# Attention inner loop on the tensor engine: scores, row-max jobs and value matmuls split by head pair and interleaved

A Trainium2 kernel in raw Bass, reviewed for correctness before it was run.

## The reference

~~~python
import numpy as np
import jax
import jax.numpy as jnp
def _softmax(x, axis=-1):
    return jax.nn.softmax(x, axis=axis)
def _gelu(x):
    return jax.nn.gelu(x, approximate=True)
def _silu(x):
    return jax.nn.silu(x)
def _sigmoid(x):
    return jax.nn.sigmoid(x)
def _layernorm(x, axis=-1, eps=1e-05):
    m = jnp.mean(x, axis=axis, keepdims=True)
    v = jnp.var(x, axis=axis, keepdims=True)
    return (x - m) / jnp.sqrt(v + eps)
def _scatter_add(tgt, idx, src, axis=0):
    return tgt.at[idx].add(src)
def _segment_sum(src, seg, n):
    return jax.ops.segment_sum(src, seg, n)
kernel_name = 'mk_seq_postln_d2_jaxref_r8_15b184'
def setup_inputs(seed: int=0):
    np.random.seed(seed)
    _w = jnp.asarray
    def _L0_attn_setup():
        import jax, jax.numpy as jnp
        import numpy as np
        B, T, D, H = (1, 512, 128, 16)
        DK = D // H
        SCALE = 1.0 / float(np.sqrt(DK))
        NEG = -1000000000.0
        key = jax.random.key(seed)
        k1, k2, k3 = jax.random.split(key, 3)
        x = jax.random.normal(k1, (B, T, D), dtype=jnp.float32)
        Wqkv = jax.random.normal(k2, (3 * D, D), dtype=jnp.float32) * 0.02
        Wout = jax.random.normal(k3, (D, D), dtype=jnp.float32) * 0.02
        return {'x': x, 'Wqkv': Wqkv, 'Wout': Wout}
    _L0_attn_in = _L0_attn_setup()
    def _L0_ffn_setup():
        import jax, jax.numpy as jnp
        import numpy as np
        B, S, D, F, E, K = (2, 256, 128, 256, 8, 2)
        key = jax.random.key(seed)
        ks = jax.random.split(key, 5)
        scale = 0.02
        return {'x': jax.random.normal(ks[0], (B, S, D), dtype=jnp.float32), 'Wg': jax.random.normal(ks[1], (E, D), dtype=jnp.float32) * scale, 'W1': jax.random.normal(ks[2], (E, F, D), dtype=jnp.float32) * scale, 'W2': jax.random.normal(ks[3], (E, F, D), dtype=jnp.float32) * scale, 'W3': jax.random.normal(ks[4], (E, D, F), dtype=jnp.float32) * scale}
    _L0_ffn_in = _L0_ffn_setup()
    def _L1_attn_setup():
        import jax, jax.numpy as jnp
        import numpy as np
        DIM = 128
        NUM_HEADS = 16
        HEAD_DIM = DIM // NUM_HEADS
        def _rope_tables(seq_len, dim, dtype):
            inv_freq = 1.0 / 10000.0 ** (jnp.arange(0, dim, 2, dtype=jnp.float32) / dim)
            t = jnp.arange(seq_len, dtype=jnp.float32)
            freqs = jnp.outer(t, inv_freq)
            return (jnp.cos(freqs).astype(dtype), jnp.sin(freqs).astype(dtype))
        def _apply_rope(x, cos_emb, sin_emb):
            x1 = x[..., 0::2]
            x2 = x[..., 1::2]
            return jnp.concatenate((x1 * cos_emb - x2 * sin_emb, x1 * sin_emb + x2 * cos_emb), axis=-1)
        key = jax.random.key(seed)
        k_x, k_qkv, k_out, k_b = jax.random.split(key, 4)
        B, S, D = (2, 256, DIM)
        x = jax.random.normal(k_x, (B, S, D), dtype=jnp.float32)
        w_qkv = jax.random.normal(k_qkv, (3 * D, D), dtype=jnp.float32) * (1.0 / np.sqrt(D))
        w_out = jax.random.normal(k_out, (D, D), dtype=jnp.float32) * (1.0 / np.sqrt(D))
        b_out = jax.random.normal(k_b, (D,), dtype=jnp.float32) * 0.01
        return {'x': x, 'w_qkv': w_qkv, 'w_out': w_out, 'b_out': b_out}
    _L1_attn_in = _L1_attn_setup()
    def _L1_ffn_setup():
        import jax, jax.numpy as jnp
        import numpy as np
        key = jax.random.key(seed)
        ks = jax.random.split(key, 6)
        B, L, D, E = (4, 256, 128, 4)
        H = 4 * D
        x = jax.random.normal(ks[0], (B, L, D), dtype=jnp.float32)
        rW1 = jax.random.normal(ks[1], (D, 2 * D), dtype=jnp.float32) * (2.0 / D) ** 0.5
        rb1 = jnp.zeros((2 * D,), dtype=jnp.float32)
        rW2 = jax.random.normal(ks[2], (2 * D, E), dtype=jnp.float32) * (2.0 / (2 * D)) ** 0.5
        rb2 = jnp.zeros((E,), dtype=jnp.float32)
        We1 = jax.random.normal(ks[3], (E, D, H), dtype=jnp.float32) * (2.0 / D) ** 0.5
        be1 = jnp.zeros((E, H), dtype=jnp.float32)
        We2 = jax.random.normal(ks[4], (E, H, D), dtype=jnp.float32) * (2.0 / H) ** 0.5
        be2 = jnp.zeros((E, D), dtype=jnp.float32)
        return {'x': x, 'rW1': rW1, 'rb1': rb1, 'rW2': rW2, 'rb2': rb2, 'We1': We1, 'be1': be1, 'We2': We2, 'be2': be2}
    _L1_ffn_in = _L1_ffn_setup()
    _d = {'L0_attn_x': _L0_attn_in['x'], 'L0_attn_Wqkv': _L0_attn_in['Wqkv'], 'L0_attn_Wout': _L0_attn_in['Wout'], 'L0_ffn_Wg': _L0_ffn_in['Wg'], 'L0_ffn_W1': _L0_ffn_in['W1'], 'L0_ffn_W2': _L0_ffn_in['W2'], 'L0_ffn_W3': _L0_ffn_in['W3'], 'L1_attn_w_qkv': _L1_attn_in['w_qkv'], 'L1_attn_w_out': _L1_attn_in['w_out'], 'L1_attn_b_out': _L1_attn_in['b_out'], 'L1_ffn_rW1': _L1_ffn_in['rW1'], 'L1_ffn_rb1': _L1_ffn_in['rb1'], 'L1_ffn_rW2': _L1_ffn_in['rW2'], 'L1_ffn_rb2': _L1_ffn_in['rb2'], 'L1_ffn_We1': _L1_ffn_in['We1'], 'L1_ffn_be1': _L1_ffn_in['be1'], 'L1_ffn_We2': _L1_ffn_in['We2'], 'L1_ffn_be2': _L1_ffn_in['be2']}
    _x0 = _d['L0_attn_x']
    _d['L0_attn_x'] = jax.random.normal(jax.random.fold_in(jax.random.key(seed), 1), (4, 1024, 128), dtype=_x0.dtype)
    del _x0
    return _d
def reference(L0_attn_x, L0_attn_Wqkv, L0_attn_Wout, L0_ffn_Wg, L0_ffn_W1, L0_ffn_W2, L0_ffn_W3, L1_attn_w_qkv, L1_attn_w_out, L1_attn_b_out, L1_ffn_rW1, L1_ffn_rb1, L1_ffn_rW2, L1_ffn_rb2, L1_ffn_We1, L1_ffn_be1, L1_ffn_We2, L1_ffn_be2):
    def _L0_attn_ref(x, Wqkv, Wout):
        import jax, jax.numpy as jnp
        import numpy as np
        B, T, D, H = (1, 512, 128, 16)
        DK = D // H
        SCALE = 1.0 / float(np.sqrt(DK))
        NEG = -1000000000.0
        b, t, d = x.shape
        qkv = jnp.einsum('btd,ed->bte', x, Wqkv)
        qkv = qkv.reshape(b, t, 3, H, DK).transpose(2, 0, 3, 1, 4)
        q, k, v = (qkv[0], qkv[1], qkv[2])
        scores = jnp.einsum('bhtd,bhsd->bhts', q, k) * SCALE
        scores = jnp.clip(scores, -10.0, 10.0)
        mask = jnp.triu(jnp.full((t, t), NEG, dtype=scores.dtype), k=1)
        scores = scores + mask[None, None, :, :]
        attn = jax.nn.softmax(scores, axis=-1)
        out = jnp.einsum('bhts,bhsd->bhtd', attn, v)
        out = out.transpose(0, 2, 1, 3).reshape(b, t, d)
        return jnp.einsum('btd,ed->bte', out, Wout)
    def _L0_ffn_ref(x, Wg, W1, W2, W3):
        import jax, jax.numpy as jnp
        import numpy as np
        B, S, D, F, E, K = (2, 256, 128, 256, 8, 2)
        k = K
        scores = jnp.einsum('bsd,ed->bse', x, Wg)
        topk_scores, topk_idx = jax.lax.top_k(scores, k)
        topk_probs = jax.nn.softmax(topk_scores, axis=-1)
        h1 = jnp.einsum('bsd,efd->bsef', x, W1)
        h2 = jnp.einsum('bsd,efd->bsef', x, W2)
        hidden = jax.nn.silu(h1) * h2
        expert_out = jnp.einsum('bsef,edf->bsed', hidden, W3)
        onehot = jax.nn.one_hot(topk_idx, scores.shape[-1], dtype=x.dtype)
        gating = jnp.einsum('bsk,bske->bse', topk_probs, onehot)
        return jnp.einsum('bse,bsed->bsd', gating, expert_out)
    def _L1_attn_ref(x, w_qkv, w_out, b_out):
        import jax, jax.numpy as jnp
        import numpy as np
        DIM = 128
        NUM_HEADS = 16
        HEAD_DIM = DIM // NUM_HEADS
        def _rope_tables(seq_len, dim, dtype):
            inv_freq = 1.0 / 10000.0 ** (jnp.arange(0, dim, 2, dtype=jnp.float32) / dim)
            t = jnp.arange(seq_len, dtype=jnp.float32)
            freqs = jnp.outer(t, inv_freq)
            return (jnp.cos(freqs).astype(dtype), jnp.sin(freqs).astype(dtype))
        def _apply_rope(x, cos_emb, sin_emb):
            x1 = x[..., 0::2]
            x2 = x[..., 1::2]
            return jnp.concatenate((x1 * cos_emb - x2 * sin_emb, x1 * sin_emb + x2 * cos_emb), axis=-1)
        B, S, D = x.shape
        H, hd = (NUM_HEADS, HEAD_DIM)
        qkv = jnp.einsum('bsd,ed->bse', x, w_qkv)
        q, k, v = jnp.split(qkv, 3, axis=-1)
        q, k, v = (t.reshape(B, S, H, hd).transpose(0, 2, 1, 3) for t in (q, k, v))
        cos_emb, sin_emb = _rope_tables(S, hd, x.dtype)
        q = _apply_rope(q, cos_emb, sin_emb)
        k = _apply_rope(k, cos_emb, sin_emb)
        scores = jnp.einsum('bhqd,bhkd->bhqk', q, k) / jnp.sqrt(jnp.asarray(hd, x.dtype))
        attn = jax.nn.softmax(scores, axis=-1)
        out = jnp.einsum('bhqk,bhkd->bhqd', attn, v)
        out = out.transpose(0, 2, 1, 3).reshape(B, S, D)
        return jnp.einsum('bsd,ed->bse', out, w_out) + b_out
    def _L1_ffn_ref(x, rW1, rb1, rW2, rb2, We1, be1, We2, be2):
        import jax, jax.numpy as jnp
        import numpy as np
        E = We1.shape[0]
        top_k = min(2, E)
        rh = jax.nn.gelu(x @ rW1 + rb1, approximate=False)
        router_logits = rh @ rW2 + rb2
        router_probs = jax.nn.softmax(router_logits, axis=-1)
        expert_weights, expert_indices = jax.lax.top_k(router_probs, top_k)
        one_hot = jax.nn.one_hot(expert_indices, E, dtype=x.dtype)
        token_mask = one_hot.sum(axis=2)
        combine_w = (one_hot * expert_weights[..., None]).sum(axis=2)
        out = jnp.zeros_like(x)
        for e in range(E):
            xi = x * token_mask[..., e:e + 1]
            h = jax.nn.gelu(xi @ We1[e] + be1[e], approximate=False)
            yo = h @ We2[e] + be2[e]
            out = out + yo * combine_w[..., e:e + 1]
        return out
    x = L0_attn_x
    x = _layernorm(x + _L0_attn_ref(x, L0_attn_Wqkv, L0_attn_Wout), axis=-1)
    x = _layernorm(x + _L0_ffn_ref(x, L0_ffn_Wg, L0_ffn_W1, L0_ffn_W2, L0_ffn_W3), axis=-1)
    x = _layernorm(x + _L1_attn_ref(x, L1_attn_w_qkv, L1_attn_w_out, L1_attn_b_out), axis=-1)
    x = _layernorm(x + _L1_ffn_ref(x, L1_ffn_rW1, L1_ffn_rb1, L1_ffn_rW2, L1_ffn_rb2, L1_ffn_We1, L1_ffn_be1, L1_ffn_We2, L1_ffn_be2), axis=-1)
    return x
_drawn_inputs = setup_inputs
def setup_inputs(seed=0):
    import zlib
    import numpy as np
    out = dict(_drawn_inputs(seed))
    spreads = {'L1_ffn_rb1': (0.0, 0.1),
     'L1_ffn_rb2': (0.0, 0.1),
     'L1_ffn_be1': (0.0, 0.1),
     'L1_ffn_be2': (0.0, 0.1)}
    factors = {'L0_attn_Wqkv': 2.831, 'L0_attn_Wout': 3.474, 'L0_ffn_Wg': 2.697, 'L0_ffn_W1': 2.708}
    for name, (base, spread) in spreads.items():
        noise = np.random.default_rng([zlib.crc32(name.encode()), seed]).standard_normal(out[name].shape)
        drawn = base * np.exp(spread * noise) if base else spread * noise
        out[name] = jnp.asarray(drawn.astype(out[name].dtype))
    for name, factor in factors.items():
        out[name] = (out[name] * factor).astype(out[name].dtype)
    return out
~~~

## The kernel before

This version passed the check below.

Parts that the change does not touch are left out, as marked.

~~~python
from contextlib import ExitStack
import numpy as np
import concourse.bass as bass
from concourse import mybir
ALU = mybir.AluOpType
ACT = mybir.ActivationFunctionType
AXX = mybir.AxisListType.X
F32 = mybir.dt.float32
F32R = mybir.dt.float32r
U32 = mybir.dt.uint32
P = 128
B, T, D, H = 4, 1024, 128, 16
DK = D // H
NTOK = B * T
CH = 512
TPC = CH // P
CPB = T // CH
KT = T // P
NT = NTOK // P
HG = 4
G = H // HG
NG = B * G
SLOT = 32
E0, F0 = 8, 256
E1, F1 = 4, 512
NH = E0 * F0 // P
assert NH == E1 * F1 // P
SCALE = float(DK) ** -0.5
CLIP = 10.0
EPS = 1e-5
NS = 2
NP = 4
AHEAD = 2
MJ = 4
def steps_of(causal):
    out = []
    for qc in range(CPB):
        for kt in range(KT if not causal else (qc + 1) * TPC):
            q0 = max(qc * CH, kt * P) if causal else qc * CH
            out.append([qc, kt, q0, (qc + 1) * CH - q0, False])
        out[-1][4] = True
    return out
class Layer:
    def __init__(self, n, sem):
# ... lines 45 to 47 left out
        self.S = len(self.steps)
        self.rows = 4 * DK if self.causal else 3 * DK + 2
        self.loads = 4 * HG if self.causal else 2 * HG
        assert self.S % NP == 0
        self.last = [s for s, x in enumerate(self.steps) if x[4]]
# ... lines 53 to 56 left out
        self.turn_next = None if self.causal else 12
        self.jobs = 2 if self.causal else 4
        self.stacks_loaded = [sem(f"l{n}_stacks_loaded{p}") for p in range(2)]
        self.v_staged = sem(f"l{n}_v_staged")
        self.scores_ready = sem(f"l{n}_scores_ready")
        self.exp_done = sem(f"l{n}_exp_done")
        self.pv_done = sem(f"l{n}_pv_done")
        self.o_free = sem(f"l{n}_o_free")
        self.o_saved = sem(f"l{n}_o_saved")
# ... lines 66 to 76 left out
    def job_norm_prev(self, i):
        return self.jobs * i - (1 if self.causal else 0)
    def job_turn_here(self, i):
        return self.jobs * i + 1
    def job_norm_0(self, i):
        return self.jobs * i + (0 if self.causal else 2)
    def job_turn_next(self, i):
        return self.jobs * i + 3
    def max_jobs_at(self, s, nxt):
        if self.causal:
            return []
        first = MJ * (s - self.max_step)
        if first < 0:
            return [(0, first + k + MJ * self.S) for k in range(MJ)]
        return [(1, first + k) for k in range(MJ)] if nxt else []
    def around(self, i, s, prev, nxt):
        if s < 0:
            return (i - 1, s + self.S) if prev else None
        if s >= self.S:
            return (i + 1, s - self.S) if nxt else None
        return i, s
class Chain:
# ... lines 99 to 108 left out
def build_program(nc, d, out):
    with ExitStack() as ctx:
        def sb(name, shape, dt=F32):
            return ctx.enter_context(nc.sbuf_tensor(name, shape, dt))
        def sem(name):
            return ctx.enter_context(nc.semaphore(name))
        bank = [ctx.enter_context(nc.psum_tensor(f"bank{i}", [P, CH], F32)) for i in range(4)]
        score = [ctx.enter_context(nc.psum_tensor(f"score{i}", [P, 2, CH], F32)) for i in range(NS)]
        hbank = [score[0][:, 0, :], score[0][:, 1, :], score[1][:, 0, :], score[1][:, 1, :]]
        ident = sb("ident", [P, P])
        tri = sb("tri", [P, P])
# ... lines 120 to 149 left out
        with ExitStack() as overlay:
            def osb(name, shape, dt=F32):
                return overlay.enter_context(nc.sbuf_tensor(name, shape, dt))
            k_st = [osb(f"k_st{p}", [P, T], F32R) for p in range(2)]
            q_st = [osb(f"q_st{p}", [P, T], F32R) for p in range(2)]
            v_st = [osb(f"v_st{p}", [P, KT, HG, SLOT]) for p in range(2)]
            probs = [osb(f"probs{p}", [P, HG, CH]) for p in range(NP)]
            o_sb = osb("o_sb", [P, CH])
# ... lines 158 to 163 left out
        with ExitStack() as overlay:
# ... lines 165 to 185 left out
            with ExitStack() as layer_only:
                rope_a = layer_only.enter_context(nc.sbuf_tensor("rope_a", [P, T], F32))
                rope_b = layer_only.enter_context(nc.sbuf_tensor("rope_b", [P, T], F32))
                rot = [layer_only.enter_context(nc.sbuf_tensor(f"rot{i}", [P, CH], F32)) for i in range(4)]
            with ExitStack() as layer_only:
                rh = layer_only.enter_context(nc.sbuf_tensor("rh", [P, 2, CH], F32))
                we2 = layer_only.enter_context(nc.sbuf_tensor("we2", [P, NH, P], F32))
        q_scr = [nc.dram_tensor(f"q_scr{n}", [B, 2 + n, P, T], F32, kind="Internal").ap() for n in range(2)]
        k_scr = [nc.dram_tensor(f"k_scr{n}", [B, 2 + n, P, T], F32, kind="Internal").ap() for n in range(2)]
# ... lines 195 to 204 left out
        FILLS = 1
# ... lines 206 to 227 left out
                self.ot_ready = sem(f"st{n}_ot_ready")
                self.o_proj = sem(f"st{n}_o_proj")
                self.router_in = sem(f"st{n}_router_in")
                self.gate_pre = sem(f"st{n}_gate_pre")
                self.gate_exp = sem(f"st{n}_gate_exp")
                self.gates = sem(f"st{n}_gates")
                self.gates_turned = sem(f"st{n}_gates_turned")
                self.gate_t = sem(f"st{n}_gate_t")
                self.gbc_ready = sem(f"st{n}_gbc_ready")
                self.gbc_saved = sem(f"st{n}_gbc_saved")
                self.h_ready = sem(f"st{n}_h_ready")
                self.x_upper = sem(f"st{n}_x_upper")
                self.x_lower = sem(f"st{n}_x_lower")
                self.router_h = sem(f"st{n}_router_h")
                self.s_done = sem(f"st{n}_s_done")
                self.hid_ready = sem(f"st{n}_hid_ready")
                self.y_done = sem(f"st{n}_y_done")
                self.y_saved = sem(f"st{n}_y_saved")
                self.y_turned = sem(f"st{n}_y_turned")
                self.stats = sem(f"st{n}_stats")
                self.rstd = sem(f"st{n}_rstd")
                self.stats2 = sem(f"st{n}_stats2")
                self.rstd2 = sem(f"st{n}_rstd2")
                self.norm2 = sem(f"st{n}_norm2")
                self.chain = sem(f"st{n}_chain")
                self.back_chain = sem(f"st{n}_back_chain")
                self.pool_chain = sem(f"st{n}_pool_chain")
                if n == 1:
                    self.u_done = sem("st1_u_done")
                    self.x_kept = sem("st1_x_kept")
                    self.rot_done = sem("st1_rot_done")
                    self.rot_sum = sem("st1_rot_sum")
                    self.qk_ready = sem("st1_qk_ready")
                    self.v_ready = sem("st1_v_ready")
                    self.xt2_turned = sem("st1_xt2_turned")
                    self.xt2_ready = sem("st1_xt2_ready")
                else:
                    self.rh_ready = sem("st2_rh_ready")
        stages = [Stage(n) for n in range(3)]
        block = ctx.enter_context(nc.Block())
        FIRST = [(ident, "ident"), (w_qkv0, "w_qkv0")]
        CONSTS = [(tri, "tri"), (iota8, "iota8"), (w_o[0], "w_o0"), (w_o[1], "w_o1"), (expert_raw, "expert_row")]
        WEIGHTS = [(w_qkv1, "w_qkv1"), (wg, "wg"), (w3, "w3"), (rw1, "rw1"), (rb1, "rb1"), (rw2, "rw2"),
                   (be1, "be1"), (be2, "be2")]
        ALL_CONSTS = 16 * len(CONSTS)
        ALL_W = 16 * (len(WEIGHTS) + 3)
        x_tiles = d["x"].rearrange("(t p) c -> p t c", p=P)
        out_tiles = out.rearrange("(t p) c -> p t c", p=P)
        def bg(i):
            return i // G, i % G
        def o_bank(L, qc):
            return bank[qc] if L.causal else bank[3 * qc]
        def spare_bank(L, qc):
            return bank[3] if L.causal else bank[3 - 3 * qc]
        def pe_max_job(pe, L, i, p, m):
            qt, half, j = m // (HG * 2), m // HG % 2, m % HG
            r = slice(SLOT * j, SLOT * j + 3 * DK)
            pe.wait_ge(L.smax_free, i * L.max_jobs + m + 1)
            nc.tensor.matmul(bank[1 + m % 2][:, :], q_st[p][r, qt * P:(qt + 1) * P],
                             k_st[p][r, half * CH:(half + 1) * CH],
                             start=True, stop=True).then_inc(L.smax_ready, 1)
        def pe_turn(pe, L, i, half, job):
            pe.wait_ge(L.negmax_ready, CPB * i + half + 1)
            pe.wait_ge(L.spare_free, job + 1)
            for t in range(TPC):
                last = nc.tensor.transpose(spare_bank(L, 1 - half)[0:2 * HG, t * P:(t + 1) * P],
                                           negmax2[:, half * TPC + t, :], ident[:, :])
            last.then_inc(L.spare_ready, 1)
        def pe_norm(pe, L, chunk, qc, job):
            pe.wait_ge(L.o_saved, chunk + 1)
            pe.wait_ge(L.spare_free, job + 1)
            for t in range(TPC):
                last = nc.tensor.transpose(spare_bank(L, 1 - qc)[:, t * P:(t + 1) * P],
                                           o_sb[:, t * P:(t + 1) * P], ident[:, :])
            last.then_inc(L.spare_ready, 1)
        def pe_scores(pe, L, i, p, s):
            qc, kt, q0, w, _ = L.steps[s]
            for hp in range(HG // 2):
                pe.wait_ge(L.exp_done, 2 * (i * L.S + s) + hp + 1)
                for a in range(2):
                    r = slice(SLOT * (2 * hp + a), SLOT * (2 * hp + a) + L.rows)
                    last = nc.tensor.matmul(score[hp][:, a, 0:w], k_st[p][r, kt * P:(kt + 1) * P],
                                            q_st[p][r, q0:q0 + w], start=True, stop=True)
                last.then_inc(L.scores_ready, 1)
        def pe_loaded(pe, L, i, p, s):
            if L.causal and s == 0:
                pe.wait_ge(L.stacks_loaded[p], 16 * L.loads * (i // 2 + 1))
            if not L.causal and s in (0, L.S // CPB):
                pe.wait_ge(L.aug_loaded[p][s // (L.S // CPB)], 16 * 2 * (i // 2 + 1))
        def pe_values(pe, L, i, p, s):
            qc, kt, q0, w, last_step = L.steps[s]
            wait_probs(pe, L, i, s, 1)
            if s == 0:
                pe.wait_ge(L.v_staged, i + 1)
            if kt == 0:
                pe.wait_ge(L.o_free, CPB * i + qc + 1)
                if not L.causal:
                    pe.wait_ge(L.spare_free, 1 + turn_job(L, i, qc) + 1)
            for j in range(HG):
                last = nc.tensor.matmul(o_bank(L, qc)[SLOT * j:SLOT * (j + 1), q0 - qc * CH:q0 - qc * CH + w],
                                        v_st[p][:, kt, j, :], probs[s % NP][:, j, 0:w],
                                        start=(kt == 0), stop=last_step, tile_position=(0, SLOT * j))
            last.then_inc(L.pv_done, 1)
        def pe_round(pe, L, i, p, prev, nxt):
            for s in range(L.S):
                ahead = L.around(i, s + AHEAD, prev, nxt)
                if ahead:
                    ap = p if s + AHEAD < L.S else 1 - p
                    pe_loaded(pe, L, ahead[0], ap, ahead[1])
                    pe_scores(pe, L, ahead[0], ap, ahead[1])
                jobs = L.max_jobs_at(s, nxt)
                for k, m in jobs[:MJ // 2]:
                    if m == 0:
                        pe.wait_ge(L.stacks_loaded[1 - p], 16 * L.loads * ((i + 1) // 2 + 1))
                    pe_max_job(pe, L, i + k, (1 - p) if k else p, m)
                pe_values(pe, L, i, p, s)
                for k, m in jobs[MJ // 2:]:
                    pe_max_job(pe, L, i + k, (1 - p) if k else p, m)
                if prev and s == L.norm_prev:
                    pe_norm(pe, L, CPB * i - 1, 1, L.job_norm_prev(i))
                if s == L.turn_here:
                    pe_turn(pe, L, i, 1, L.job_turn_here(i))
                if s == L.norm_0:
                    pe_norm(pe, L, CPB * i, 0, L.job_norm_0(i))
                if nxt and s == L.turn_next:
                    pe_turn(pe, L, i + 1, 0, L.job_turn_next(i))
        def pe_attention(pe, L):
            pe.wait_ge(L.stacks_loaded[0], 16 * L.loads)
            if not L.causal:
                pe.wait_ge(ones_loaded, 16 * 2 * HG)
                for m in range(first_max_jobs(L)):
                    pe_max_job(pe, L, 0, 0, m)
                    if m == L.max_jobs // CPB + MJ - 1:
                        pe_turn(pe, L, 0, 0, 0)
            pe_loaded(pe, L, 0, 0, 0)
            for s in range(AHEAD):
                pe_scores(pe, L, 0, 0, s)
            pe_round(pe, L, 0, 0, False, True)
            with pe.Fori(0, NG // 2 - 1) as u:
                pe_round(pe, L, 2 * u + 1, 1, True, True)
                pe_round(pe, L, 2 * u + 2, 0, True, True)
            pe_round(pe, L, NG - 1, 1, True, False)
            pe_norm(pe, L, CPB * NG - 1, 1, L.jobs * NG - 1)
        def first_max_jobs(L):
            return MJ * (L.S - L.max_step)
        def act_exp(act, L, i, s):
            w = L.steps[s][3]
            act.wait_ge(L.pv_done, i * L.S + s + 1)
            for hp in range(HG // 2):
                act.wait_ge(L.scores_ready, 2 * (i * L.S + s) + hp + 1)
                nc.scalar.activation(probs[s % NP][:, 2 * hp:2 * hp + 2, 0:w], score[hp][:, :, 0:w], ACT.Exp,
                                     scale=SCALE).then_inc(L.exp_done, 1)
        def wait_probs(eng, L, i, s, hp):
            if L.causal:
                eng.wait_ge(L.clip_done, 2 * (i * L.S + s) + hp + 1)
            else:
                eng.wait_ge(L.exp_done, NS + 2 * (i * L.S + s) + hp + 1)
        def turn_job(L, i, half):
            if half == 1:
                return L.job_turn_here(i)
            return 0 if isinstance(i, int) and i == 0 else L.job_turn_next(i - 1)
        def act_turn(act, L, i, p, half, job):
            if not isinstance(i, int) or i > 0:
                act.wait_ge(L.aug_loaded[1 - p][half], 32 * ((i - 1) // 2 + 1))
            act.wait_ge(L.spare_ready, job + 1)
            nc.scalar.activation(negmax_t[:, half * CH:(half + 1) * CH], spare_bank(L, 1 - half)[0:2 * HG, :],
                                 ACT.Copy).then_inc(L.spare_free, 1)
        def act_round(act, L, i, p, prev, nxt):
            for s in range(L.S):
                ahead = L.around(i, s + AHEAD, prev, nxt)
                if ahead:
                    act_exp(act, L, *ahead)
                if s == L.turn_here:
                    act_turn(act, L, i, p, 1, L.job_turn_here(i))
                if nxt and s == L.turn_next:
                    act_turn(act, L, i + 1, 1 - p, 0, L.job_turn_next(i))
        def act_attention(act, L):
            if not L.causal:
                act_turn(act, L, 0, 0, 0, 0)
            for s in range(AHEAD):
                act_exp(act, L, 0, s)
            act_round(act, L, 0, 0, False, True)
            with act.Fori(0, NG // 2 - 1) as u:
                act_round(act, L, 2 * u + 1, 1, True, True)
                act_round(act, L, 2 * u + 2, 0, True, True)
            act_round(act, L, NG - 1, 1, True, False)
        dve_chain = [None]
        def dve_clip(dve, L, i, s):
            qc, kt, q0, w, _ = L.steps[s]
            for hp in range(HG // 2):
                dve.wait_ge(L.exp_done, NS + 2 * (i * L.S + s) + hp + 1)
                e = probs[s % NP][:, 2 * hp:2 * hp + 2, :]
                ins = nc.vector.tensor_scalar(e[:, :, 0:w], e[:, :, 0:w], float(np.exp(-CLIP)),
                                              float(np.exp(CLIP)), ALU.max, ALU.min)
                if q0 == kt * P:
                    dve_chain[0].link(ins)
                    ins = nc.vector.tensor_tensor(e[:, :, 0:P], e[:, :, 0:P],
                                                  tri[:, None, :].broadcast_to([P, 2, P]), ALU.mult)
                ins.then_inc(L.clip_done, 1)
        def dve_norm(dve, L, job, tile, qc, g):
            c = dve_chain[0]
            turned = spare_bank(L, 1 - qc)[:, :].rearrange("p (t j c) -> p t j c", t=TPC, j=HG)
            dve.wait_ge(L.spare_ready, job + 1)
            dst = o_tm[:, bass.ds(tile, TPC), bass.ds(g * HG * DK, HG * DK)].rearrange("p t (j c) -> p t j c", c=DK)
            c.link(nc.vector.reciprocal(o_rcp[:, :, :], turned[:, :, :, DK]))
            c.link(nc.vector.tensor_tensor(dst, turned[:, :, :, 0:DK],
                                           o_rcp[:, :, :, None].broadcast_to([P, TPC, HG, DK]), ALU.mult))
            dve.sem_inc(L.spare_free, 1)
            dve.sem_inc(L.normed, 1)
        def dve_max_job(dve, L, i, m):
            qt, half, j = m // (HG * 2), m // HG % 2, m % HG
            dve.wait_ge(L.smax_ready, i * L.max_jobs + m + 1)
            nc.vector.tensor_reduce(negmax_h[:, qt, j, half:half + 1], bank[1 + m % 2][:, :], AXX, ALU.max,
                                    negate=True).then_inc(L.smax_free, 1)
        def dve_negmax(dve, L, i, half):
            q = slice(half * TPC, (half + 1) * TPC)
            dve.wait_ge(L.smax_free, NS + i * L.max_jobs + (half + 1) * (L.max_jobs // CPB))
            c = dve_chain[0]
            c.link(nc.vector.tensor_tensor(negmax[:, q, :], negmax_h[:, q, :, 0], negmax_h[:, q, :, 1], ALU.min))
            c.link(nc.vector.tensor_copy(negmax2[:, q, 0:HG].bitcast(F32R), negmax[:, q, :]))
            nc.vector.tensor_tensor(negmax2[:, q, HG:2 * HG].bitcast(F32R), negmax[:, q, :],
                                    negmax2[:, q, 0:HG], ALU.subtract).then_inc(L.negmax_ready, 1)
        def dve_max_step(dve, L, i, jobs):
            for k, m in jobs:
                dve_max_job(dve, L, i + k, m)
                if (m + 1) % (L.max_jobs // CPB) == 0:
                    dve_negmax(dve, L, i + k, (m + 1) // (L.max_jobs // CPB) - 1)
        def clips(L, steps):
            return sum(2 * (L.causal and L.steps[s][2] == L.steps[s][1] * P) for s in steps)
        def links(L, prev, nxt):
            n = 2 * (1 + prev) + (0 if L.causal else 2 * (1 + nxt))
            return n + clips(L, range(0 if nxt else AHEAD, L.S))
        def dve_round(dve, L, i, prev, nxt):
            b, g = bg(i)
            for s, (qc, kt, q0, w, last_step) in enumerate(L.steps):
                if last_step:
                    dve.wait_ge(L.pv_done, NP + i * L.S + s + 1)
                    nc.vector.tensor_copy(o_sb[:, :], o_bank(L, qc)[:, :]).then_inc(L.o_saved, 1)
                    dve.wait_ge(L.o_saved, CPB * i + qc + 1)
                    dve.sem_inc(L.o_free, 1)
                ahead = L.around(i, s + AHEAD, prev, nxt)
                if ahead:
                    if L.causal:
                        dve_clip(dve, L, *ahead)
                dve_max_step(dve, L, i, L.max_jobs_at(s, nxt))
                if prev and s == L.norm_prev:
                    pb, pg = bg(i - 1)
                    dve_norm(dve, L, L.job_norm_prev(i), pb * KT + TPC, 1, pg)
                if s == L.norm_0:
                    dve_norm(dve, L, L.job_norm_0(i), b * KT, 0, g)
        def dve_attention(dve, L):
# ... lines 479 to 486 left out
            for s in range(AHEAD):
                if L.causal:
                    dve_clip(dve, L, 0, s)
            dve_round(dve, L, 0, False, True)
            total = c.n
            per = links(L, True, True)
            with dve.Fori(0, NG // 2 - 1) as u:
                for k in range(2):
                    c.at(total + (2 * u + k) * per)
                    dve_round(dve, L, 2 * u + 1 + k, True, True)
                    assert c.n == per
            total += (NG - 2) * per
            c.at(total)
            dve_round(dve, L, NG - 1, True, False)
            dve_norm(dve, L, L.jobs * NG - 1, (B - 1) * KT + TPC, 1, G - 1)
        def pool_stage_v(pool, L, i, p):
            b, g = bg(i)
            src = v_all[:, bass.ds(b * KT, KT), bass.ds(g * HG * DK, HG * DK)].rearrange("p t (j c) -> p t j c", c=DK)
            nc.gpsimd.tensor_copy(v_st[p][:, :, :, 0:DK], src).then_inc(L.v_staged, 1)
        def pool_attention(pool, L):
# ... lines 507 to 511 left out
            with pool.Fori(0, NG // 2 - 1) as u:
                for p in range(2):
                    pool.wait_ge(L.pv_done, NP + (2 * u + p + 1) * L.S)
                    pool_stage_v(pool, L, 2 * u + p + 2, p)
        def sp_load_stacks(sp, L, i, p):
            b, g = bg(i)
            for j in range(HG):
                def halves(scr, first, n):
                    return scr[L.n][bass.ds(b, 1), first:first + n, bass.ds(g * HG * DK + j * DK, DK), :].rearrange(
                        "b t c n -> (b t) c n")
                r = SLOT * j
                if L.causal:
                    for t in range(2):
                        rt = slice(r + 2 * DK * t, r + 2 * DK * (t + 1))
                        sp.dma_start(k_st[p][rt, :].bitcast(F32), halves(k_scr, 0, 2)).then_inc(L.stacks_loaded[p], 16)
                        sp.dma_start(q_st[p][rt, :].bitcast(F32),
                                     halves(q_scr, t, 1).broadcast_to([2, DK, T])).then_inc(L.stacks_loaded[p], 16)
                else:
                    rt = slice(r, r + 3 * DK)
                    sp.dma_start(k_st[p][rt, :].bitcast(F32), halves(k_scr, 0, 3)).then_inc(L.stacks_loaded[p], 16)
                    sp.dma_start(q_st[p][rt, :].bitcast(F32), halves(q_scr, 0, 3)).then_inc(L.stacks_loaded[p], 16)
        def aug_rows(p, k):
            r = 3 * DK + k
            return q_st[p][r:r + SLOT * (HG - 1) + 1:SLOT, :].bitcast(F32)
        def sp_load_aug(sp, L, i, p, half):
            sp.wait_ge(L.spare_free, 1 + turn_job(L, i, half) + 1)
            q = slice(half * CH, (half + 1) * CH)
            for k in range(2):
                sp.dma_start(aug_rows(p, k)[:, q],
                             negmax_t[k * HG:(k + 1) * HG, q].bitcast(F32)).then_inc(L.aug_loaded[p][half], 16)
        def sp_attention(sp, L):
# ... lines 543 to 547 left out
            for p in range(2):
                if not L.causal:
                    for j in range(HG):
                        r = SLOT * j + 3 * DK
                        sp.dma_start(k_st[p][r:r + 2, :].bitcast(F32), ones_t[0:2, :]).then_inc(ones_loaded, 16)
                sp_load_stacks(sp, L, p, p)
            if L.causal:
                for t, name in WEIGHTS:
                    sp.dma_start(t[tuple(slice(None) for _ in t.shape)], d[name]).then_inc(w_loaded, 16)
                sp.dma_start(x_tm[:, :, :], x_tiles).then_inc(w_loaded, 16)
                sp.dma_start(b_o1[:, :], d["b_o1"].broadcast_to([P, D])).then_inc(w_loaded, 16)
# ... lines 559 to 563 left out
            with sp.Fori(0, NG // 2 - 1) as u:
                for k in range(2):
                    i = 2 * u + 2 + k
                    sp.wait_ge(L.scores_ready, 2 * (i - 1) * L.S)
                    sp_load_stacks(sp, L, i, k)
                    if not L.causal:
# ... lines 570 to 573 left out
        def pe_turn_tiles(dst, src):
            for t in range(TPC):
                last = nc.tensor.transpose(dst[:, t * P:(t + 1) * P], src[:, t, :], ident[:, :])
            return last
        def pe_qkv(st, w, x, par):
            for a in range(2):
                nc.tensor.matmul(hbank[2 * par + a], w[:, a, :], x[:, :], start=True, stop=True)
            for t in range(TPC):
                last = nc.tensor.matmul(bank[par][:, t * P:(t + 1) * P], x[:, t * P:(t + 1) * P], w[:, 2, :],
                                        start=True, stop=True)
            last.then_inc(st.qkv_ready, 1)
        def sp_store_halves(sp, st, n, c, b, hh):
# ... lines 586 to 592 left out
        STORES = 6 * 16
# ... lines 594 to 600 left out
        PAIR = 4 * 16
# ... lines 602 to 608 left out
        SPC = NH
# ... lines 610 to 614 left out
        def slice_of(n):
            return slice(n * P, (n + 1) * P)
        def pe_hidden(pe, st, c, par, n, layer):
            pe.wait_ge(st.s_done, c * SPC + n + 1)
# ... lines 619 to 622 left out
            for k in range(2 if layer == 0 else 1):
                for a, (w, x) in enumerate(((w_hi[k], x_hi[par]), (w_lo[k], x_hi[par]), (w_hi[k], x_lo[par]))):
                    last = nc.tensor.matmul(hbank[2 * k + n % h_banks[layer]], w[:, slice_of(n)], x[:, :], start=(a == 0),
                                            stop=(a == 2))
            last.then_inc(st.h_ready, 1)
        def pe_gate_rows(pe, st, c, e, layer):
            if e == 0:
                pe.wait_ge(st.gate_t, c + 1)
            pe.wait_ge(st.gbc_saved, c * n_exp[layer] + e + 1)
            nc.tensor.matmul(bank[1][:, :], expert_row[:, e, :], gate_t[:, :], start=True,
                             stop=True).then_inc(st.gbc_ready, 1)
        def pe_beside(pe, st, n, back, front, par, layer):
            pl = plan[layer]
            if back is not None:
                if n == pl.y_turn:
                    pe.wait_ge(st.y_saved, back + 2)
                    for t in range(TPC):
                        last = nc.tensor.transpose(bank[3][:, slice_of(t)], y_sb[:, slice_of(t)], ident[:, :])
                    last.then_inc(st.y_turned, 1)
                if n == pl.x2_turn:
                    pe.wait_ge(st.norm2, back + 1)
                    pe_turn_tiles(bank[2], x_out).then_inc(st.xt2_turned, 1)
                for k, at in enumerate((pl.q, pl.k)):
                    if n == at:
# ... lines 647 to 649 left out
                        for a in range(2):
                            last = nc.tensor.matmul(bank[2 + a][:, :], w_qkv1[:, 2 * k + a, :], xt2[:, :],
                                                    start=True, stop=True)
                        last.then_inc(st.qk_ready, 1)
                if n == pl.v:
                    pe.wait_ge(st.rot_done, 2 * back + 2)
                    for t in range(TPC):
                        last = nc.tensor.matmul(bank[2][:, slice_of(t)], xt2[:, slice_of(t)], w_qkv1[:, 4, :],
                                                start=True, stop=True)
                    last.then_inc(st.v_ready, 1)
            if front is not None:
# ... lines 661 to 663 left out
                if n == pl.o_proj:
                    pe.wait_ge(st.ot_ready, front + 1)
                    if layer == 0 and back is not None:
                        pe.wait_ge(st.v_saved, back + 1)
                    for t in range(TPC):
                        last = nc.tensor.matmul(bank[2][:, slice_of(t)], ot[:, slice_of(t)], w_o[layer][:, :],
                                                start=True, stop=True)
                    last.then_inc(st.o_proj, 1)
                if n == pl.x_turn:
                    pe.wait_ge(st.norm, front + 1)
                    pe_turn_tiles(bank[3], xs[par]).then_inc(st.x_turned, 1)
                if n == pl.hidden:
                    pe.wait_ge(st.xt_ready, front + 1)
                    pe.wait_ge(st.x_upper, front + 1)
                    for f in range(2):
                        last = nc.tensor.matmul(bank[2 + f][:, :], rw1[:, slice_of(f)], xt[0][:, :], start=True,
                                                stop=True)
                    last.then_inc(st.router_h, 1)
                if n == pl.router:
                    if layer == 0:
                        pe.wait_ge(st.xt_ready, front + 1)
                        for t in range(TPC):
                            last = nc.tensor.matmul(bank[2][:, t * 8:t * 8 + 8], xt[0][:, slice_of(t)], wg[:, :],
                                                    start=True, stop=True)
                    else:
                        pe.wait_ge(st.rh_ready, front + 1)
                        for t in range(TPC):
                            for f in range(2):
                                last = nc.tensor.matmul(bank[2][:, t * E1:(t + 1) * E1], rh[:, f, slice_of(t)],
                                                        rw2[:, f, :], start=(f == 0), stop=(f == 1))
                    last.then_inc(st.router_in, 1)
                if n == pl.g_turn:
                    pe.wait_ge(st.gates, front + 1)
                    for t in range(TPC):
                        last = nc.tensor.transpose(bank[3][0:2 * E0, slice_of(t)], g_halves[:, t, :], ident[:, :])
                    last.then_inc(st.gates_turned, 1)
                if n == SPC - 1:
                    pe_gate_rows(pe, st, front, 0, layer)
        def pe_chunk(pe, st, c, par, back, front, layer):
            per = SPC // n_exp[layer]
            w = w3 if layer == 0 else we2
            for n in range(SPC):
                pe_beside(pe, st, n, back, front, 1 - par, layer)
                e = n // per + 1
                if n % per == per - 2 and e < n_exp[layer]:
                    pe_gate_rows(pe, st, c, e, layer)
                lead = n + h_lead[layer]
# ... lines 711 to 714 left out
                if n == 0:
                    pe.wait_ge(st.y_saved, c + 1)
                    if layer == 1:
                        nc.tensor.matmul(bank[0][:, :], be2[:, :], gate_t[:, :].bitcast(F32), start=True, stop=False)
                pe.wait_ge(st.hid_ready, c * SPC + n + 1)
                nc.tensor.matmul(bank[0][:, :], w[:, n, :], hid[n % 2][:, :], start=(layer == 0 and n == 0),
                                 stop=(n == SPC - 1)).then_inc(st.y_done, 1)
        def pe_end(pe, st, layer):
# ... lines 723 to 737 left out
        def act_beside(act, st, n, back, front, par, layer):
            pl = plan[layer]
            if back is not None:
                if n == pl.x2_turn:
                    act.wait_ge(st.xt2_turned, back + 1)
                    nc.scalar.activation(xt2[:, :], bank[2][:, :], ACT.Copy).then_inc(st.xt2_ready, 1)
                if layer == 0 and n in (pl.k, pl.v):
                    a = 0 if n == pl.k else 1
                    act.wait_ge(st.rot_sum, 2 * back + a + 1)
# ... lines 747 to 777 left out
        def act_chunk(act, st, c, par, back, front, layer):
            per = SPC // n_exp[layer]
            for n in range(SPC):
# ... lines 781 to 788 left out
                e = n // per + 1
                if n % per == per - 2 and e < n_exp[layer]:
                    act_gate_rows(act, st, c, e, layer)
            act.wait_ge(st.y_done, (c + 1) * SPC)
# ... lines 793 to 865 left out
        def dve_beside(dve, st, n, back, front, par, layer):
            pl = plan[layer]
            fc, bc = dve_front[0], dve_back[0]
            if back is not None:
# ... lines 870 to 887 left out
                for a, at in enumerate((pl.q, pl.k)):
                    if n == at:
                        dve.wait_ge(st.qk_ready, 2 * back + a + 1)
                        half = slice(par * CH, (par + 1) * CH)
                        nc.vector.tensor_tensor(rot[2 * a][:, :], bank[2][:, :], rope_a[:, half], ALU.mult)
                        nc.vector.tensor_tensor(rot[2 * a + 1][:, :], bank[3][:, :], rope_b[:, half],
# ... lines 894 to 930 left out
        BACK_LINKS = 2
        FRONT_LINKS = [13, 16]
# ... lines 933 to 997 left out
        def _(sp):
# ... lines 999 to 1001 left out
            for t, name in FIRST:
                sp.dma_start(t[tuple(slice(None) for _ in t.shape)], d[name]).then_inc(first_loaded, 16)
            load_x(0)
            load_x(1)
            for t, name in CONSTS:
                sp.dma_start(t[tuple(slice(None) for _ in t.shape)], d[name]).then_inc(const_loaded, 16)
            with sp.Fori(0, B - 1) as b:
                for hh in range(2):
# ... lines 1010 to 1079 left out
        def _(dve):
            for L in layers:
                dve.sem_inc(L.exp_done, NS)
                dve.sem_inc(L.pv_done, NP)
                dve.sem_inc(L.o_free, 2)
                dve.sem_inc(L.spare_free, 1)
# ... lines 1086 to 1117 left out
            dve_end(dve, stages[2], 1)
        @block.tensor
        def _(pe):
            pe.wait_ge(first_loaded, 16 * len(FIRST))
# ... lines 1122 to 1138 left out
_IN_NAMES = ["x", "ident", "tri", "expert_row", "iota8", "w_qkv0", "w_qkv1", "w_o0", "w_o1", "rope_a",
             "rope_b", "b_o1", "wg", "w1", "w2", "w3", "rw1", "rb1", "rw2", "rb2", "we1", "be1", "we2", "be2"]
def _layout(i):
# ... lines 1142 to 1150 left out
    o["iota8"] = np.tile(np.arange(E0, dtype=f), (P, 1))
    w = a["L0_attn_Wqkv"].reshape(3, P, D)
    o["w_qkv0"] = c(w.transpose(2, 0, 1))
    w = a["L1_attn_w_qkv"].reshape(3, H, DK // 2, 2, D)
    rows = [np.concatenate([w[s, :, :, t], w[s, :, :, t]], axis=1).reshape(P, D) for s in range(2) for t in range(2)]
    rows.append(a["L1_attn_w_qkv"][2 * P:])
    o["w_qkv1"] = c(np.stack(rows).transpose(2, 0, 1))
    inv = (f(1.0) / np.power(f(10000.0), np.arange(0, DK, 2, dtype=f) / f(DK))).astype(f)
    ang = np.outer(np.arange(T, dtype=f), inv).astype(f)
    cos, sin = np.cos(ang).astype(f).T, np.sin(ang).astype(f).T
    o["rope_a"] = c(np.tile(np.concatenate([cos, sin]), (H, 1)))
    o["rope_b"] = c(np.tile(np.concatenate([-sin, cos]), (H, 1)))
# ... lines 1163 to 1179 left out
def kernel(**inputs):
# ... lines 1181 to 1184 left out
    aps = {k: nc.dram_tensor(f"in_{k}", arrays[f"in_{k}"].shape, F32, kind="ExternalInput").ap() for k in _IN_NAMES}
    out = nc.dram_tensor("out_dram", (NTOK, D), F32, kind="ExternalOutput").ap()
# ... lines 1187 to 1190 left out
~~~

## The change

The attention step on the tensor engine used to issue both head pairs of scores, two row-max jobs, all four value matmuls and then two more row-max jobs. This version gives `pe_scores` and `pe_values` a head-pair argument and interleaves them. Each half step issues one pair of scores, one max job, one pair of value matmuls and another max job. The aim is that value matmuls of the first pair start as soon as that pair's exponentials are done, and that the waits of score, max and value work hide behind each other.

~~~diff
--- before.py
+++ after.py
@@ -299,51 +299,53 @@
             for t in range(TPC):
                 last = nc.tensor.transpose(spare_bank(L, 1 - qc)[:, t * P:(t + 1) * P],
                                            o_sb[:, t * P:(t + 1) * P], ident[:, :])
             last.then_inc(L.spare_ready, 1)
-        def pe_scores(pe, L, i, p, s):
+        def pe_scores(pe, L, i, p, s, hp):
             qc, kt, q0, w, _ = L.steps[s]
-            for hp in range(HG // 2):
-                pe.wait_ge(L.exp_done, 2 * (i * L.S + s) + hp + 1)
-                for a in range(2):
-                    r = slice(SLOT * (2 * hp + a), SLOT * (2 * hp + a) + L.rows)
-                    last = nc.tensor.matmul(score[hp][:, a, 0:w], k_st[p][r, kt * P:(kt + 1) * P],
-                                            q_st[p][r, q0:q0 + w], start=True, stop=True)
-                last.then_inc(L.scores_ready, 1)
+            pe.wait_ge(L.exp_done, 2 * (i * L.S + s) + hp + 1)
+            for a in range(2):
+                r = slice(SLOT * (2 * hp + a), SLOT * (2 * hp + a) + L.rows)
+                last = nc.tensor.matmul(score[hp][:, a, 0:w], k_st[p][r, kt * P:(kt + 1) * P],
+                                        q_st[p][r, q0:q0 + w], start=True, stop=True)
+            last.then_inc(L.scores_ready, 1)
         def pe_loaded(pe, L, i, p, s):
             if L.causal and s == 0:
                 pe.wait_ge(L.stacks_loaded[p], 16 * L.loads * (i // 2 + 1))
             if not L.causal and s in (0, L.S // CPB):
                 pe.wait_ge(L.aug_loaded[p][s // (L.S // CPB)], 16 * 2 * (i // 2 + 1))
-        def pe_values(pe, L, i, p, s):
+        def pe_values(pe, L, i, p, s, hp):
             qc, kt, q0, w, last_step = L.steps[s]
-            wait_probs(pe, L, i, s, 1)
-            if s == 0:
+            wait_probs(pe, L, i, s, hp)
+            if s == 0 and hp == 0:
                 pe.wait_ge(L.v_staged, i + 1)
-            if kt == 0:
+            if kt == 0 and hp == 0:
                 pe.wait_ge(L.o_free, CPB * i + qc + 1)
                 if not L.causal:
                     pe.wait_ge(L.spare_free, 1 + turn_job(L, i, qc) + 1)
-            for j in range(HG):
+            for j in (2 * hp, 2 * hp + 1):
                 last = nc.tensor.matmul(o_bank(L, qc)[SLOT * j:SLOT * (j + 1), q0 - qc * CH:q0 - qc * CH + w],
                                         v_st[p][:, kt, j, :], probs[s % NP][:, j, 0:w],
                                         start=(kt == 0), stop=last_step, tile_position=(0, SLOT * j))
-            last.then_inc(L.pv_done, 1)
+            if hp == HG // 2 - 1:
+                last.then_inc(L.pv_done, 1)
         def pe_round(pe, L, i, p, prev, nxt):
             for s in range(L.S):
                 ahead = L.around(i, s + AHEAD, prev, nxt)
+                jobs = L.max_jobs_at(s, nxt)
+                if jobs and jobs[0][1] == 0:
+                    pe.wait_ge(L.stacks_loaded[1 - p], 16 * L.loads * ((i + 1) // 2 + 1))
                 if ahead:
                     ap = p if s + AHEAD < L.S else 1 - p
                     pe_loaded(pe, L, ahead[0], ap, ahead[1])
-                    pe_scores(pe, L, ahead[0], ap, ahead[1])
-                jobs = L.max_jobs_at(s, nxt)
-                for k, m in jobs[:MJ // 2]:
-                    if m == 0:
-                        pe.wait_ge(L.stacks_loaded[1 - p], 16 * L.loads * ((i + 1) // 2 + 1))
-                    pe_max_job(pe, L, i + k, (1 - p) if k else p, m)
-                pe_values(pe, L, i, p, s)
-                for k, m in jobs[MJ // 2:]:
-                    pe_max_job(pe, L, i + k, (1 - p) if k else p, m)
+                for hp in range(HG // 2):
+                    if ahead:
+                        pe_scores(pe, L, ahead[0], ap, ahead[1], hp)
+                    for k, m in jobs[2 * hp:2 * hp + 1]:
+                        pe_max_job(pe, L, i + k, (1 - p) if k else p, m)
+                    pe_values(pe, L, i, p, s, hp)
+                    for k, m in jobs[2 * hp + 1:2 * hp + 2]:
+                        pe_max_job(pe, L, i + k, (1 - p) if k else p, m)
                 if prev and s == L.norm_prev:
                     pe_norm(pe, L, CPB * i - 1, 1, L.job_norm_prev(i))
                 if s == L.turn_here:
                     pe_turn(pe, L, i, 1, L.job_turn_here(i))
@@ -360,9 +362,10 @@
                     if m == L.max_jobs // CPB + MJ - 1:
                         pe_turn(pe, L, 0, 0, 0)
             pe_loaded(pe, L, 0, 0, 0)
             for s in range(AHEAD):
-                pe_scores(pe, L, 0, 0, s)
+                for hp in range(HG // 2):
+                    pe_scores(pe, L, 0, 0, s, hp)
             pe_round(pe, L, 0, 0, False, True)
             with pe.Fori(0, NG // 2 - 1) as u:
                 pe_round(pe, L, 2 * u + 1, 1, True, True)
                 pe_round(pe, L, 2 * u + 2, 0, True, True)
~~~

## The check

The check is the build for the chip, then a run in the instruction-level simulator with its race detector on. The run must end, and the outputs must be finite and agree with the reference within bounds. The ways it can end:

A. it passes
B. a data race: two accesses to the same memory (SBUF, PSUM or DRAM) that nothing orders, a PSUM bank conflict among them
C. a semaphore race: a wait that different increments can meet, or an increment or clear that is not ordered with a wait and can change what the wait sees
D. deadlock or hang: instructions wait on each other for ever, whether the build finds the cycle, the simulator stops, or the run times out
E. NaN or inf turns up in an output or on the way
F. wrong values: finite, but they differ from the reference by more than the check allows
G. a read of memory that was never written or still holds another tile's data, or an access out of bounds
H. the build refuses the kernel: no space, an operand or instruction that the hardware rules do not allow, or a check of the builder such as low-precision accumulation
I. the chip stops the program with an error

## The review, before the run

**Max jobs against the DVE (least trusted).** `pe_max_job` waits `smax_free >= i * L.max_jobs + m + 1`. `dve_negmax` adds `NS` to its own `smax_free` wait, so the semaphore is primed with 2, one credit for each of banks 1 and 2. Job m therefore needs the DVE reduction of job m-2.

In layer 1, S = 2·8 = 16 and `max_jobs` = 64 = `MJ`·S. Every step of a round with `nxt` true therefore carries four jobs f..f+3, whatever `max_step` is. The last steps of the two chunks are s = 7 and s = 15.

DVE order at a last step is:
- First `dve.wait_ge(L.pv_done, NP + i * L.S + s + 1)`.
- Then the copy to `o_sb`.
- Only after these, `dve_max_step` for the same s.

`pv_done` is primed with `NP`, so that wait needs the value matmuls of step s itself.

The old PE order was jobs f and f+1, `pe_values(s)`, then jobs f+2 and f+3. The first two jobs ran on reductions from step s-1. The values then raised `pv_done`, the DVE passed its wait, and the later jobs got their credits.

The new PE order at s is: scores hp0, f, values hp0, f+1, scores hp1, f+2, values hp1, f+3. `jobs[2 * hp:2 * hp + 1]` with hp = 1 puts f+2 in front of `pe_values(..., 1)`. Only that call raises the semaphore: `if hp == HG // 2 - 1: last.then_inc(L.pv_done, 1)`.

Tracing layer 1, round 0, s = 7:
- The DVE has reduced everything through job f-1, so f and f+1 can issue.
- Job f+2 needs job f reduced.
- The DVE is held at `pv_done >= 4 + 7 + 1 = 12`, and the count is 11.
- The twelfth increment is the hp1 value matmul of step 7, queued on PE behind f+2.

PE waits for the DVE and the DVE waits for PE. Both queues run in order, and no other instruction reduces job f or raises `pv_done`. Non-last steps do not show this, because there the DVE reaches `dve_max_step` without a `pv_done` wait.

**Layer 0.** `max_jobs_at` returns `[]` for the causal layer, so it has no such cycle. Values hp wait `clip_done` for their own pair, and the DVE produces pair 0 before pair 1, two steps ahead. This part should run to its end.

**Score banks.** `pe_scores` keeps `exp_done >= 2 * (i * L.S + s) + hp + 1`, which with two primed credits means the exp of (s-1, hp) has read `score[hp]`. Safe.

**Probs slots.** ACT rewrites `probs[s % NP]` after `pv_done` for step s-4. That increment sits on the last hp1 matmul, and matmuls complete in program order, so the hp0 reads are covered. The count is still one per step.

**Output accumulation.** Each head writes its own 32-partition quadrant with `start=(kt == 0)`. Interleaved max jobs write banks 1 and 2, while `o_bank` in layer 1 is bank 0 or 3. No other group's start clears these bits.

**`o_free`, `v_staged`, `spare_free`.** They are waited for only at hp 0. The hp1 matmuls follow in the same queue, so this is safe.

**`stacks_loaded` wait.** It moved ahead of the scores, guarded by `jobs and jobs[0][1] == 0`. The load for round i+1 waits only for scores through round i-1, so the earlier position adds no cycle that the shown lines reveal.

**Shapes, dtypes, numerics.** Operands and the order of accumulation per head are unchanged. No new uninitialised read appears.

Chances: A 3%, B 1%, C 1%, D 93%, E 0.3%, F 0.7%, G 0.3%, H 0.5%, I 0.2%.

Forecast: D

## The result

The version deadlocked.

~~~text
DeadlockException: Deadlock detected!
simulate(): machine quiescent with 26 timeline(s) still parked — deadlock:
  core 0 I-11544: parked on SemWait { wait: SyncWait { sync_type: semaphore, id: 133, ant_name: Some("l1_pv_done"), wait_mode: sem_ge_reg, wait_value: None, wait_reg: Some("Pool_tmp_784") }, receive_overhead_ns: 8 }
  core 0 I-1940: parked on SemWait { wait: SyncWait { sync_type: semaphore, id: 131, ant_name: Some("l1_scores_ready"), wait_mode: sem_ge_imm, wait_value: Some(21), wait_reg: None }, receive_overhead_ns: 8 }
  core 0 I-1942: parked on DeviceAcquire { device: Engine { engine: Activation, component: WAIT_STAGE }, role: OTHER, parts: DeviceParts { mask: 65535, mode: 0 } }
  core 0 I-1944: parked on DeviceAcquire { device: Engine { engine: Activation, component: WAIT_STAGE }, role: OTHER, parts: DeviceParts { mask: 65535, mode: 0 } }
  core 0 I-459: parked on SemWait { wait: SyncWait { sync_type: semaphore, id: 137, ant_name: Some("l1_spare_free"), wait_mode: sem_ge_imm, wait_value: Some(5), wait_reg: None }, receive_overhead_ns: 0 }
  core 0 I-5019: parked on SemWait { wait: SyncWait { sync_type: semaphore, id: 133, ant_name: Some("l1_pv_done"), wait_mode: sem_ge_imm, wait_value: Some(12), wait_reg: None }, receive_overhead_ns: 7 }
  core 0 I-5021: parked on DeviceAcquire { device: Engine { engine: DVE, component: WAIT_STAGE }, role: OTHER, parts: DeviceParts { mask: 65535, mode: 0 } }
  core 0 I-8916: parked on DeviceAcquire { device: Engine { engine: PE, component: WAIT_STAGE }, role: OTHER, parts: DeviceParts { mask: 65535, mode: 0 } }
  core 0 I-8916: parked on SemWait { wait: SyncWait { sync_type: semaphore, id: 145, ant_name: Some("l1_smax_free"), wait_mode: sem_ge_imm, wait_value: Some(83), wait_reg: None }, receive_overhead_ns: 29 }
  core 0 I-8918: parked on DeviceAcquire { device: Engine { engine: PE, component: WAIT_STAGE }, role: OTHER, parts: DeviceParts { mask: 65535, mode: 0 } }
  core 0 I-8919: parked on DeviceAcquire { device: Engine { engine: PE, component: WAIT_STAGE }, role: OTHER, parts: DeviceParts { mask: 65535, mode: 0 } }
  core 0 I-8921: parked on DeviceAcquire { device: Engine { engine: PE, component: WAIT_STAGE }, role: OTHER, parts: DeviceParts { mask: 65535, mode: 0 } }
  core 0 I-8923: parked on DeviceAcquire { device: Engine { engine: PE, component: WAIT_STAGE }, role: OTHER, parts: DeviceParts { mask: 65535, mode: 0 } }
  core 0 I-8924: parked on DeviceAcquire { device: Engine { engine: PE, component: WAIT_STAGE }, role: OTHER, parts: DeviceParts { mask: 65535, mode: 0 } }
[cut]
~~~

## The repair

A later version passed the same check. Against the failing version:

~~~diff
--- before.py
+++ after.py
@@ -457,28 +457,28 @@
                     dve_negmax(dve, L, i + k, (m + 1) // (L.max_jobs // CPB) - 1)
         def clips(L, steps):
             return sum(2 * (L.causal and L.steps[s][2] == L.steps[s][1] * P) for s in steps)
         def links(L, prev, nxt):
             n = 2 * (1 + prev) + (0 if L.causal else 2 * (1 + nxt))
             return n + clips(L, range(0 if nxt else AHEAD, L.S))
         def dve_round(dve, L, i, prev, nxt):
             b, g = bg(i)
             for s, (qc, kt, q0, w, last_step) in enumerate(L.steps):
+                ahead = L.around(i, s + AHEAD, prev, nxt)
+                if ahead:
+                    if L.causal:
+                        dve_clip(dve, L, *ahead)
+                dve_max_step(dve, L, i, L.max_jobs_at(s, nxt))
                 if last_step:
                     dve.wait_ge(L.pv_done, NP + i * L.S + s + 1)
                     nc.vector.tensor_copy(o_sb[:, :], o_bank(L, qc)[:, :]).then_inc(L.o_saved, 1)
                     dve.wait_ge(L.o_saved, CPB * i + qc + 1)
                     dve.sem_inc(L.o_free, 1)
-                ahead = L.around(i, s + AHEAD, prev, nxt)
-                if ahead:
-                    if L.causal:
-                        dve_clip(dve, L, *ahead)
-                dve_max_step(dve, L, i, L.max_jobs_at(s, nxt))
                 if prev and s == L.norm_prev:
                     pb, pg = bg(i - 1)
                     dve_norm(dve, L, L.job_norm_prev(i), pb * KT + TPC, 1, pg)
                 if s == L.norm_0:
                     dve_norm(dve, L, L.job_norm_0(i), b * KT, 0, g)
         def dve_attention(dve, L):
             c = dve_chain[0] = Chain(dve, L.chain)
             for p in range(2):
                 nc.vector.memset(v_st[p][:, :, :, :], 0.0).then_inc(fills, 1)
~~~

## Which parts matter

Each of these was run through the same check:

- only the part of the repair at lines 466 to 466 (from `if last_step:`) of the failing version: was refused by the build ("AssertionError:  /   line 1195, in kernel: build_program(nc, aps, out) /   line 1087, in build_program: @block.vector")
- only the part of the repair at lines 471 to 475 (from `ahead = L.around(i, s + AHEAD, prev, nxt)`) of the failing version: was refused by the build ("AssertionError:  /   line 1185, in kernel: build_program(nc, aps, out) /   line 1077, in build_program: @block.vector")

## Why

The fault is a wait cycle between PE and DVE in layer 1, caused by the new position of one max job.

**Order on PE.** In the new `pe_round`, the half step with hp = 1 runs `pe_scores`, then `for k, m in jobs[2 * hp:2 * hp + 1]`, then `pe_values(pe, L, i, p, s, hp)`. The third job of the step is therefore queued before the second value call. Only that call signals the step, by `if hp == HG // 2 - 1` and `last.then_inc(L.pv_done, 1)`. The old code ran two jobs, then all the values, then the other two jobs.

**Order on DVE.** In `dve_round`, a last step begins with `dve.wait_ge(L.pv_done, NP + i * L.S + s + 1)` and the copy to `o_sb`. `dve_max_step` for the same step comes after it.

**Arithmetic.** The DVE is parked on `l1_pv_done` at 12. That is 4 + 0 + 7 + 1, the last step of the first chunk of round 0. PE is parked on `l1_smax_free` at 83.
- `pe_max_job` waits for `i * L.max_jobs + m + 1`. With 64 jobs per round, 83 is round 1, m = 18.
- Jobs come in fours, so step 7 carries m = 16 to 19, and 18 is its third.
- With two priming credits, which `dve_negmax` implies, and 80 reductions finished, the count is 82. The 83rd needs the reduction of m = 16.
- That reduction stands on the DVE behind the wait for 12. The count there is 11, and its twelfth increment stands on PE behind the job waiting for 83. The cycle is closed.

The other printed waits fit. ACT waits for `l1_scores_ready` at 21, the first half of step 10. PE had issued both halves of step 9, which makes 20. The wait for `l1_spare_free` at 5 belongs to the turn after step 12, and Pool waits on a later `pv_done`. They follow from the cycle.

**The repair.** It moves the `ahead` block and `dve_max_step` in front of `if last_step:`. At step 7 the DVE now reduces m = 16 first, which brings `smax_free` to 83. PE issues m = 18 and then the second value call, so `pv_done` reaches 12. The last job, m = 19, waits for the reduction of m = 17, which comes earlier. The DVE then meets a wait that is already satisfied. This removes the cycle rather than hiding it. Step 15 had the same order and is cured in the same way.

The line that matters for this cycle is the moved `dve_max_step`. The moved `dve_clip` runs only for `L.causal`, while every semaphore in the printed part of the message is of layer 1, so it plays no part in this deadlock.

**The partial runs.** One part only inserts the block and so runs it twice. The other only deletes it and so never runs it. Both were refused with an `AssertionError` under `@block.vector`. The failing assertion is not printed; the link count `assert c.n == per` is a candidate. The two runs show that the halves of the move do not stand alone, and they do not separate the max jobs from the clips.

A smaller cure in the tensor code would be to issue the third job after the second value call, as the old order did. Not run. Moving `dve_max_step` alone is also not run. The message is cut after part of its 26 timelines, and the values held by the semaphores are worked out here, not printed.

## On a chip

A chip would hang too: TensorE issues matmuls in program order and VectorE is a strict FIFO, so neither engine can pass its wait. This rests on the Trainium skill's page "TensorE: Matmul & The Clock Gate" for the order, and on the code for the cycle. It was not run on a chip.

## The review in hindsight

The forecast was right, and so was the place. The step that decided it was writing both queues for a last step in order: "`jobs[2 * hp:2 * hp + 1]` with hp = 1 puts f+2 in front of `pe_values(..., 1)`", set against a DVE that waits for `pv_done` before it reduces anything of that step.

The numbers came out as traced. The review gave `pv_done >= 4 + 7 + 1 = 12` with a count of 11, and the tool prints a wait for 12. It named the third job of the step as the blocked one, and the printed 83 is the third job of its group of four. It also explained why other steps pass: there the DVE reaches `dve_max_step` with no `pv_done` wait before it.

The priming of `smax_free` was inferred from `dve_negmax`, since its own line is among those left out. The printed 83 agrees with that reading. No real flaw shows in the review.

## What to carry to other kernels

When a signalled piece of work is split and other work is moved in between, find which fragment still carries the increment and list everything now queued in front of it. Then write the consumer's queue in order and look for a wait on that increment that stands before the instruction freeing the moved work. Trace the special trips, such as the last step of a chunk, because here the cycle existed only where the DVE had an extra wait. If the producer's order changes, the consumer's order may have to change with it, as the passing repair did.
